# A change to a kernel

A Trainium2 kernel in raw Bass for eight cores. Each change is traced through the code before it is run; then its result is given, and at the end why.

## The inputs

From the reference program:

~~~python
kernel_name = 'mk_sandwich_d1_jaxref_2048_5f0d7f'
def setup_inputs(seed: int = 0):
    np.random.seed(seed)
    _w = jnp.asarray
    def _L0_attn_setup():
        import jax, jax.numpy as jnp
        import numpy as np
        import math
        D = 256
        N = 2048
        B = 8
        N_PLUS_1 = 2048
        key = jax.random.key(seed)
        k1, k2, k3, k4, k5 = jax.random.split(key, 5)
        scale = 1.0 / math.sqrt(D)
        return {'Z_in': jax.random.normal(k1, (B, D + 1, N), dtype=jnp.float32), 'A_l': jax.random.normal(k2, (D, D), dtype=jnp.float32) * scale, 'r_l': jax.random.normal(k3, (1,), dtype=jnp.float32), 'B_l': jax.random.normal(k4, (D, D), dtype=jnp.float32) * scale, 'C_l': jax.random.normal(k5, (D, D), dtype=jnp.float32) * scale}
    _L0_attn_in = _L0_attn_setup()
    def _L0_ffn_setup():
        import jax, jax.numpy as jnp
        import numpy as np
        HIDDEN = 2048
        INTER = 5632
        B, S = (2, 2048)
        def _ternary(key, shape):
            return jax.random.randint(key, shape, -1, 2).astype(jnp.float32)
        key = jax.random.key(seed)
        ks = jax.random.split(key, 7)
        x = jax.random.normal(ks[0], (B, S, HIDDEN), dtype=jnp.float32)
        gate_w = _ternary(ks[1], (INTER, HIDDEN))
        up_w = _ternary(ks[2], (INTER, HIDDEN))
        down_w = _ternary(ks[3], (HIDDEN, INTER))
        gate_s = jax.random.uniform(ks[4], (INTER,), minval=0.01, maxval=0.1, dtype=jnp.float32)
        up_s = jax.random.uniform(ks[5], (INTER,), minval=0.01, maxval=0.1, dtype=jnp.float32)
        down_s = jax.random.uniform(ks[6], (HIDDEN,), minval=0.01, maxval=0.1, dtype=jnp.float32)
        return {'x': x, 'gate_w': gate_w, 'up_w': up_w, 'down_w': down_w, 'gate_s': gate_s, 'up_s': up_s, 'down_s': down_s}
    _L0_ffn_in = _L0_ffn_setup()
    _d = {
        "L0_attn_Z_in": _L0_attn_in["Z_in"],
        "L0_attn_A_l": _L0_attn_in["A_l"],
        "L0_attn_r_l": _L0_attn_in["r_l"],
        "L0_attn_B_l": _L0_attn_in["B_l"],
        "L0_attn_C_l": _L0_attn_in["C_l"],
        "L0_ffn_gate_w": _L0_ffn_in["gate_w"],
        "L0_ffn_up_w": _L0_ffn_in["up_w"],
        "L0_ffn_down_w": _L0_ffn_in["down_w"],
        "L0_ffn_gate_s": _L0_ffn_in["gate_s"],
        "L0_ffn_up_s": _L0_ffn_in["up_s"],
        "L0_ffn_down_s": _L0_ffn_in["down_s"],
    }
    _x0 = _d["L0_attn_Z_in"]
    _d["L0_attn_Z_in"] = jax.random.normal(jax.random.fold_in(jax.random.key(seed), 1), (4, 2048, 2048), dtype=_x0.dtype)
    del _x0
    return _d
~~~

## The kernel

This version passes the check below. Parts that the changes do not touch are left out, as marked.

~~~python
from contextlib import ExitStack
import numpy as np
import ml_dtypes
import concourse.bass as bass
import concourse.mybir as mybir
from concourse.bass_utils import run_bass_kernel_spmd
F32 = mybir.dt.float32
BF16 = mybir.dt.bfloat16
AF = mybir.ActivationFunctionType
ALU = mybir.AluOpType
AX = mybir.AxisListType
P = 128
D = 2048
R = 1024
DT = R // P
NT = D // P
MQ = 512
NQ = D // MQ
J = 256
II = 5632
IT = II // P
HT = D // P
EPS = 1e-5
ORD = [2, 3, 0, 1, 4, 5, 6, 7]
BLKS = [6] * 6 + [8]
BASE = [sum(BLKS[:b]) for b in range(len(BLKS))]
NB = len(BLKS)
WS = 3
HS = 10
NM = IT
# ... lines 31 to 35 left out
PROD = {1: (A11, B11), 2: (A12, B21), 3: (S4, B22), 4: (A22, T4),
        5: (S1, T1), 6: (S2, T2), 7: (S3, T3)}
FULL, HEAD, REST = range(3)
COLS = (slice(0, MQ), slice(0, MQ - P), slice(MQ - P, MQ))
EARLY = 2
C_RL, C_MK, C_OM, C_LM, C_GS, C_US = 0, 1, 9, 17, 18, 62
C_N = 106
def build_nc():
    nc = bass.Bass("TRN2", target_bir_lowering=False,
                   dynamic_dma_scratch_size=4096)
    t_x = nc.dram_tensor("x", [R, D], F32, kind="ExternalInput")
    t_xf = nc.dram_tensor("xcol", [DT - 2, P, NT, P], F32, kind="ExternalInput")
    t_xtop = nc.dram_tensor("xtop", [J, D], F32, kind="ExternalInput")
    t_bc = nc.dram_tensor("bc", [P, 3, 2, J], F32, kind="ExternalInput")
    t_cpk = nc.dram_tensor("cpk", [P, C_N], F32, kind="ExternalInput")
    t_idm = nc.dram_tensor("idm", [P, 2, P], BF16, kind="ExternalInput")
    t_gu = nc.dram_tensor("gu", [NM, P, 4, R], F32, kind="ExternalInput")
    t_dw = nc.dram_tensor("dw", [2, IT, P, 2, MQ], F32, kind="ExternalInput")
    t_ds = nc.dram_tensor("dsr", [P, D], F32, kind="ExternalInput")
    t_y = nc.dram_tensor("y", [R, D], F32, kind="ExternalOutput")
    t_c21 = nc.dram_tensor("c21", [4, P, R], F32, kind="Internal")
    es = ExitStack()
    glob = ExitStack()
    def sb(name, shape, dtype=F32, stack=glob):
        return stack.enter_context(nc.sbuf_tensor(name, shape, dtype))
    cpk = sb("cpks", [P, C_N])
    idm = sb("idms", [P, 2, P], BF16)
    eps_c = sb("eps_c", [P, 1])
# ... lines 64 to 83 left out
    cN = sb("cN", [P, DT])
# ... lines 85 to 91 left out
    wsq = sb("wsq", [P, DT])
    vw = sb("vw", [P, DT])
    lnW = sb("lnW", [P, DT])
    rW = sb("rW", [P, DT])
    bW = sb("bW", [P, DT])
    nmW = sb("nmW", [P, DT])
    wpart = sb("wpart", [P, 2, NQ])
    qpart = sb("qpart", [P, 2, NQ])
    def views(size, *groups):
        out = []
        for group in groups:
            with ExitStack() as s:
                out.append([sb(n, sh, dt, s) for n, sh, dt in group])
        sb(f"hold{nc.sbuf_base}", [P, size // 4])
        return out
# ... lines 107 to 114 left out
     (x1r, junk, _, accl), (_, dwm), (_, wx, tmpe, wse)) = views(
# ... lines 116 to 130 left out
    ((xf, xT, xr), (wr, ws, sg, dwr, dS), (_, dwl), (_, dsB)) = views(
        70656,
        [("xf", [P, 3, NT, P], F32), ("xT", [P, 3, NT, P], BF16),
         ("xr", [P, 4, D], F32)],
        [("wr", [P, WS, 4, R], BF16), ("ws", [P, 2, 2, R], BF16),
         ("sg", [P, 4, MQ], BF16), ("dwr", [P, 2, 6, 2, MQ], BF16),
# ... lines 137 to 141 left out
    ps = psum.enter_context(nc.psum_tensor("ps", [P, 8, MQ], F32))
    GB = (6, 7)
    def t0_bank(k):
        return {5: 2, 6: 1}.get(k, k % 4)
    XT_D = (0, 1, 4, 5, 6, 7)
    def xc_by(i, nt=NT - 1):
        k = XT_D.index(i)
        return 4 * k + nt // 4 + 1
    def lt_by(i):
        return a_lt, 2 * i + 2
    def sem(name):
        return es.enter_context(nc.semaphore(name))
# ... lines 154 to 160 left out
    d_c, d_cl = sem("d_c"), sem("d_cl")
    d_ds, d_xo6, d_xo7 = sem("d_ds"), sem("d_xo6"), sem("d_xo7")
    d_ya = sem("d_ya")
    d_y = [sem(f"d_y{k}") for k in range(4)]
    d_xf = [sem(f"d_xf{s}") for s in range(3)]
    g_own, g_mu, p_mu, v_mb = (sem(n) for n in (
        "g_own", "g_mu", "p_mu", "v_mb"))
# ... lines 168 to 171 left out
    p_p, p_d = sem("p_p"), sem("p_d")
    v_eps, v_idle, v_own, v_mv, v_g, v_nb, v_xn, v_v, v_att = (
        sem(n) for n in ("v_eps", "v_idle", "v_own", "v_mv", "v_g", "v_nb",
                         "v_xn", "v_v", "v_att"))
    v_xt, v_st, v_nmu, v_ss, v_epi, v_va, v_x1, v_vb, v_ng = (
        sem(n) for n in ("v_xt", "v_st", "v_nmu", "v_ss", "v_epi", "v_va",
                         "v_x1", "v_vb", "v_ng"))
    v_ts, v_ws, v_j, v_h, v_a = (sem(n) for n in (
        "v_ts", "v_ws", "v_j", "v_h", "v_a"))
    v_w4, v_dt, v_ds = sem("v_w4"), sem("v_dt"), sem("v_ds")
    v_p, v_sc, v_vw, v_bw, v_st6, v_st7 = (sem(n) for n in (
        "v_p", "v_sc", "v_vw", "v_bw", "v_st6", "v_st7"))
    a_own, a_rx, a_xn, a_v, a_att, a_xt, a_amx, a_cast, a_sd = (
        sem(n) for n in ("a_own", "a_rx", "a_xn", "a_v", "a_att",
                         "a_xt", "a_amx", "a_cast", "a_sd"))
    a_sq1, a_rn, a_sq2, a_r2, a_lnf, a_s, a_c = (sem(n) for n in (
        "a_sq1", "a_rn", "a_sq2", "a_r2", "a_lnf", "a_s", "a_c"))
    a_sqw, a_rw, a_nrm = sem("a_sqw"), sem("a_rw"), sem("a_nrm")
    a_st = sem("a_st")
    ATT_A = [(0, 2, 3, 5, 7), (0, 2, 3, 5, 7), (0, 2, 4, 6), (0, 2, 4, 6)]
    def att_by(n):
        on_a = sum(p in ATT_A[q] for q in range(4) for p in range(8)
                   if 8 * q + p <= n)
        if n % 8 in ATT_A[n // 8]:
            return a_att, on_a
        return v_att, n + 1 - on_a + (n == 31)
    def pair_bank(n):
        q, p = n // 8, n % 8
        return (4, 6, 0)[n % 3 if q < 2 else (p + 1) % 2]
    MIX = [(0, 0), (0, 1), (0, 2), (1, 0), (1, 1), (0, 3), (1, 2), (1, 3)]
    MIX += [(i, q) for i in range(2, DT) for q in range(NQ)]
    MIX_N = {t: k + 1 for k, t in enumerate(MIX)}
# ... lines 204 to 206 left out
    P_EARLY = [(2, 1, FULL), (2, 2, FULL), (0, 1, FULL), (1, 1, FULL),
# ... lines 208 to 211 left out
    P_N = {t: i + 1 for i, t in enumerate(P_EARLY)}
    def pn(m, k, c=FULL):
        if (m, k, c) in P_N:
            return P_N[m, k, c]
        n = len(P_EARLY)
        if k in (1, 2):
            return n + 7 * (m - 3) + {1: 4, 2: 6}[k]
        n += 7 * (m - 2)
        if m == NM - 1:
            return n + {6: 1, 5: 2, 7: 3, 4: 4, 3: 5}[k]
        return n + {6: 1, 5: 2, 7: 3, 4: 5, 3: 7}[k]
    C_EARLY = [(0, 1, FULL), (1, 1, FULL), (0, 6, HEAD), (1, 6, HEAD),
               (2, 1, FULL), (0, 7, HEAD), (1, 7, HEAD), (0, 6, REST),
               (1, 6, REST), (0, 7, REST), (1, 7, REST)]
    C_N_EARLY = {t: i + 1 for i, t in enumerate(C_EARLY)}
    def cn(m, k, c=FULL):
        if (m, k, c) in C_N_EARLY:
            return C_N_EARLY[m, k, c]
        return len(C_EARLY) + 3 * (m - 2) + {1: 0, 6: 1, 7: 2}[k]
    def tmp_of(m, k):
        if m < EARLY or (m, k) == (EARLY, 1):
            return tmpe[:, 3 * m + {1: 0, 6: 1, 7: 2}[k], :]
        return tmp[:, (3 * (m - 2) + {1: 0, 6: 1, 7: 2}[k] - 1) % 4, :]
    J_EARLY = [(0, 2, FULL), (1, 2, FULL), (0, 7, HEAD), (1, 7, HEAD),
               (0, 3, HEAD), (1, 3, HEAD), (0, 7, REST), (1, 7, REST),
               (0, 3, REST), (1, 3, REST), (2, 2, FULL)]
    J_N = {t: i + 1 for i, t in enumerate(J_EARLY)}
    def jn(m, k, c=FULL):
        if (m, k, c) in J_N:
            return J_N[m, k, c]
        n = len(J_EARLY)
        if k == 2:
            return n + 3 * (m - 3) + 2
        n += 3 * (m - 2)
        if m == NM - 1:
            return n + {7: 1, 3: 2}[k]
        return n + {7: 1, 3: 3}[k]
    H_EARLY = [(0, 0, FULL), (1, 1, HEAD), (1, 0, HEAD), (0, 1, HEAD),
               (1, 1, REST), (1, 0, REST), (0, 1, REST)]
    H_N = {t: i + 1 for i, t in enumerate(H_EARLY)}
    def hn(gi, h, c=REST):
        if gi < 2:
            return H_N[gi, h, FULL if (gi, h) == (0, 0) else c]
        return len(H_EARLY) + 4 * (gi // 2 - 1) + {
            (0, 0): 1, (1, 1): 2, (1, 0): 3, (0, 1): 4}[(gi % 2, h)]
    def wn(m, k):
        return 3 * m + k
    TS = (T1, T2, T3, T4)
    def tn(i, t):
        return 4 * (i - 4) + TS.index(t) + 1
    def banks_of(m):
        if m < EARLY:
            return m, 2 + m
        r = 2 * (m - 2)
        return (4, 6, 7)[r % 3], (4, 6, 7)[(r + 1) % 3]
    def bank_2(m):
        return (6, 7)[m] if m < EARLY else 5
    def w_by(m):
        if m == 3:
            return d_wx, 16
        return d_w[m % WS], 16 * (m // WS + (0 if m % WS == 0 and m > 3 else 1))
    def w_of(m):
        return wx[:, :, :] if m == 3 else wr[:, m % WS, :, :]
    LI_H = {2: (0, 0), 7: (1, 1), 4: (1, 0), 3: (0, 1)}
    LAST = DT - 1
    LB = NB - 1
    def blk_of(gi):
        return next(k for k in range(NB) if gi < BASE[k] + BLKS[k])
    def w_at(m, k):
        if k == S4 and m < EARLY:
            return wse[:, m, :]
        if k in (S1, S4):
            return ws[:, m % 2, 0, :]
        if k == S2:
            return ws[:, m % 2, 1, :]
        return w_of(m)[:, k, :]
    def dw_row(gi, hc):
        k = gi - BASE[LB]
        t = dwl[:, k] if k < 6 else dwm[:, k - 6]
        return t[:, hc % 2, hc // 2, :]
    def unit(m):
        b = blk_of(m)
        n = m - BASE[b]
        return None if b == 0 or n > 3 else 4 * (b - 1) + n
    STEPS = ((A11, B11), (A12, B21), (S2, T2), (S1, T1), (S3, T3), (S4, B22),
             (A22, T4))
    UNITS = 4 * LB
    STEP_V = {0: 1, 1: 2, 2: 3, 3: 4, 4: 5, 5: 6}
    def row(tt, lo=0, hi=D):
        if tt < 4:
            t = acch[:, tt, lo:hi]
        elif hi - lo == D:
            return accl[:, :, tt - 4, :]
        else:
            t = accl[:, lo // R, tt - 4, lo % R:lo % R + hi - lo]
        return halves(t) if hi - lo == D else t
    def halves(t):
        return t.rearrange("p (d c) -> p d c", d=2)
    def sync(e):
        def load_x(i):
            dt = ORD[i]
            e.dma_start(xr[:, i % 4, :],
                        t_x.ap()[dt * P:(dt + 1) * P, :]).then_inc(
                            d_xl[i % 4], 16)
        def store_x1(i):
            dt = ORD[i]
            e.wait_ge(v_x1, i + 1)
            e.dma_start(t_y.ap()[dt * P:(dt + 1) * P, :],
                        xr[:, i % 4, :]).then_inc(d_sp[i], 16)
        for k, (lo, hi) in enumerate([(0, R), (R, D)]):
            for jt in range(2):
                e.dma_start(xr[:, 2 + jt, lo:hi],
                            t_xtop.ap()[jt * P:(jt + 1) * P, lo:hi]).then_inc(
                                d_xt[jt][k], 16)
        e.wait_ge(d_xt[0][1], 16)
        load_x(0)
        e.dma_start(idm[:, :, :], t_idm.ap()).then_inc(d_idm, 16)
        e.dma_start(cpk[:, :], t_cpk.ap()).then_inc(d_cpk, 16)
        load_x(1)
        def load_xf(k):
            if k >= 3:
                e.wait_ge(v_xc, xc_by(XT_D[k - 3]))
            e.dma_start(xf[:, k % 3, :, :], t_xf.ap()[k]).then_inc(
                d_xf[k % 3], 16)
        load_xf(0)
        e.dma_start(stg[:, 2, :, :], t_bc.ap()[:, 2]).then_inc(d_amx, 16)
        load_xf(1)
        e.wait_ge(v_xn, 4)
# ... lines 340 to 353 left out
        e.wait_ge(p_p, pn(NM - 3, 3))
        e.dma_start(dsB[:, :], t_ds.ap()).then_inc(d_ds, 16)
        e.wait_ge(p_p, pn(NM - 1, 3))
        e.wait_ge(d_sp[6], 16)
        e.dma_start(x1r[:, 0, :], t_y.ap()[6 * P:7 * P, :]).then_inc(d_xo6, 16)
        e.wait_ge(d_c, 16 * UNITS)
        e.dma_start(accl[:, 0, :, :],
                    t_c21.ap().rearrange("t p c -> p t c")).then_inc(d_cl, 16)
        e.wait_ge(d_sp[7], 16)
        e.dma_start(x1r[:, 1, :], t_y.ap()[7 * P:8 * P, :]).then_inc(d_xo7, 16)
        for k in range(2):
            e.wait_ge(v_st6, k + 1)
            e.dma_start(t_y.ap()[6 * P:7 * P, k * R:(k + 1) * R],
                        row(6, k * R, (k + 1) * R)).then_inc(d_y[k], 16)
        for k in range(4):
            ks = slice(k * MQ, (k + 1) * MQ)
            e.wait_ge(v_st7, k + 1)
            e.dma_start(t_y.ap()[7 * P:8 * P, ks],
                        row(7, k * MQ, (k + 1) * MQ)).then_inc(d_y[k], 16)
        e.wait_ge(d_ya, 96)
        for k in range(4):
            e.wait_ge(d_y[k], 32 if k < 2 else 16)
    def gpsimd(e):
        own = [0]
        def mine(ins):
            own[0] += 1
            ins.then_inc(g_own, 1)
        def settle():
            e.wait_ge(g_own, own[0])
        def split(i):
# ... lines 384 to 394 left out
            settle()
            e.tensor_tensor(lo, mur[:, :], mid, ALU.subtract).then_inc(g_mu, 1)
        def load_w(m):
            e.dma_start(w_of(m), t_gu.ap()[m]).then_inc(w_by(m)[0], 16)
        def next_w(m):
            e.wait_ge(v_w4, m + 1)
            e.wait_ge(p_p, pn(m, 4, REST if m < EARLY else FULL))
            load_w(m + 3)
        def load_dw(b, j, p):
            gi = BASE[b] + 2 * p
            e.dma_start(
                dwr[:, j, 2 * p:2 * p + 2, :, :],
                t_dw.ap()[j, gi:gi + 2].rearrange(
                    "t p d c -> p t d c")).then_inc(d_dw[j], 16)
        def load_row(k):
            dst = dwl[:, k] if k < 6 else dwm[:, k - 6]
            e.dma_start(dst, t_dw.ap()[:, BASE[LB] + k].rearrange(
                "j p d c -> p j d c")).then_inc(d_dl[k // 6], 16)
        e.wait_ge(d_xt[0][0], 16)
        e.dma_start(bcb[:, :, :, :], t_bc.ap()[:, 0:2]).then_inc(d_bc, 16)
        split(0)
        split(1)
# ... lines 417 to 430 left out
        for m in range(2, NM):
# ... lines 432 to 434 left out
            if b:
# ... lines 436 to 444 left out
                elif b < LB and n < 4:
                    e.wait_ge(p_d, 7 * (4 * b - 2))
                    if n == 2:
                        load_dw(b, 0, 0)
# ... lines 449 to 451 left out
                elif b == LB and n < 7:
                    e.wait_ge(p_d, 7 * (4 * b - 2) if n < 4 else 28 * b)
                    for k in {2: (0,), 3: (1,), 4: (), 5: (2, 3, 4),
                              6: (5, 6, 7)}[n]:
# ... lines 456 to 460 left out
            if u is not None:
# ... lines 462 to 467 left out
                else:
                    e.dma_start(dst, stage[:, :, :],
                                accum_op=ALU.add).then_inc(d_c, 16)
        for tt in range(6):
            e.wait_ge(a_nrm, tt + 1)
            e.wait_ge(d_sp[ORD.index(tt)], 16)
            e.dma_start(halves(t_y.ap()[tt * P:(tt + 1) * P, :]), row(tt),
                        accum_op=ALU.add).then_inc(d_ya, 16)
    def tensor(e):
        def idle(n):
            for _ in range(n):
                e.matmul(ps[:, 3, :], att[:, NT - 1, 0:P],
                         att[:, NT - 1, 0:MQ], start=True, stop=True)
# ... lines 481 to 544 left out
        def t0(i, q):
            for nt in range(NT):
                t0_mm(i, q, nt)
# ... lines 548 to 664 left out
        def down_step(u, k):
            b, j, tp = u // 4, u % 4 // 2, u % 2
            first = j == 0 and tp == 0
            if k == 0:
                if first:
                    e.wait_ge(v_h, hn(BASE[b] + 4, 0))
                if tp == 0:
                    e.wait_ge(d_dw[j], 48 * (b + 1))
# ... lines 673 to 677 left out
            elif k == 1:
                if first:
                    e.wait_ge(v_h, hn(BASE[b] + 5, 0))
                if u:
                    e.wait_ge(v_a, 6 * u)
                else:
                    e.wait_ge(v_h, hn(1, 0))
                    e.wait_ge(v_j, jn(1, 3, REST))
            else:
# ... lines 687 to 690 left out
                elif first and k == 4:
                    e.wait_ge(v_ds, 4 * (3 * b + 2) + 4)
                e.wait_ge(v_a, 6 * u + k - 1)
            ka, kb = STEPS[k]
            for z in range(2):
                lo = (2 * tp + z) * P
                for p in range(3):
# ... lines 698 to 711 left out
                    t = e.matmul(
                        ps[:, 2 * (k % 2) + z, :], lhs[:, at:at + P], rhs,
                        start=(k in (0, 1, 3) and p == 0), stop=(p == 2),
                        skip_group_check=True)
            t.then_inc(p_d, 1)
        def down_mm(tt, gi, hc, bk):
            return e.matmul(
                ps[:, bk, :], hdn[:, gi % HS, tt * P:(tt + 1) * P],
                dw_row(gi, hc),
                start=(gi == BASE[LB]), stop=(gi == IT - 1))
        def down_needs(gi, tt):
            e.wait_ge(v_h, hn(gi, tt // 4))
            if tt == 0 and gi == BASE[LB]:
                e.wait_ge(d_dl[0], 96)
            if tt == 0 and gi == IT - 2:
                e.wait_ge(d_dl[1], 32)
# ... lines 728 to 742 left out
        for nt in range(NT):
# ... lines 744 to 746 left out
            if nt == 11:
                v_mm(2, (2, 3))
        def spread(i, q, lo, nt):
            if nt < lo:
                return
            at = -(-(nt - lo) * NT // (NT - lo))
            to = -(-(nt + 1 - lo) * NT // (NT - lo))
            for k in range(at, to):
                t0_mm(i, q, k)
# ... lines 756 to 818 left out
        for m in range(2, NM):
            u = unit(m)
            for k, (mm, kk) in enumerate(((m, 6), (m, 5), (m, 7), (m + 1, 1),
# ... lines 822 to 824 left out
                if u is not None:
                    down_step(u, k)
        e.wait_ge(a_st, UNITS)
        e.wait_ge(v_a, 6 * UNITS)
        for gi in range(BASE[LB], BASE[LB] + 6):
            down_needs(gi, 0)
# ... lines 831 to 834 left out
        for gi in (IT - 2, IT - 1):
            down_needs(gi, 0)
            for hc in range(4):
                t = down_mm(0, gi, hc, hc)
        t.then_inc(p_d, 1)
        for tt in range(1, DT):
            for hc in range(4):
# ... lines 842 to 845 left out
                                (v_j, jn(NM - 1, 3)))[hc])
                elif tt == 2:
                    e.wait_ge(v_a, 6 * UNITS + 1)
                else:
                    e.wait_ge(v_p, 2 * (tt - 3) + hc // 2 + 1)
                for gi in range(BASE[LB], IT):
                    if tt == 4 and hc == 0:
                        down_needs(gi, tt)
                    t = down_mm(tt, gi, hc, bk)
                t.then_inc(p_d, 1)
    def vector(e):
        own = [0]
        def mine(ins):
            own[0] += 1
            ins.then_inc(v_own, 1)
        def settle():
            e.wait_ge(v_own, own[0])
        def chunk(i, c):
            if c == 0:
                e.wait_ge(d_xl[i % 4], 16 * (i // 4 + 1))
                if i > 0:
                    e.wait_ge(v_nmu, i)
            e.bn_stats(bn6[:, c, :],
                       xr[:, i % 4, c * MQ:(c + 1) * MQ]).then_inc(v_st, 1)
        def ends(i):
# ... lines 871 to 880 left out
            if dt < 2:
# ... lines 882 to 888 left out
                e.scalar_tensor_tensor(
                    sS[:, dt:dt + 1], cpk[:, C_MK + dt:C_MK + dt + 1], rl,
                    sS[:, dt:dt + 1], ALU.mult, ALU.add).then_inc(v_ss, 1)
            else:
                if i == 0:
                    e.wait_ge(d_cpk, 16)
                e.tensor_tensor(
                    sS[:, dt:dt + 1], cpk[:, C_MK + dt:C_MK + dt + 1], rl,
                    ALU.mult).then_inc(v_ss, 1)
        def v_out(q, banks):
            e.wait_ge(p_v, 2 * q + 2)
            e.tensor_copy(V[:, 1, q * MQ:(q + 1) * MQ],
                          ps[:, banks[1], :]).then_inc(v_v, 1)
        def att_out(n):
# ... lines 903 to 910 left out
            if n == 31:
                e.wait_ge(v_att, att_by(n)[1] - 1)
                e.tensor_scalar(att[:, NT - 1, D - 1:D], att[:, NT - 1, D - 1:D],
                                cpk[:, C_LM:C_LM + 1], None,
                                ALU.mult).then_inc(v_att, 1)
        def xt_out(i):
            e.wait_ge(p_xt, 2 * i - 2)
            src = ps[:, 6:8, :].rearrange("p b c -> p (b c)")
            e.tensor_copy(xT[:, i % 3, 8:16, :],
                          src.rearrange("p (k c) -> p k c", c=P)).then_inc(
                              v_xt, 1)
        def center(i, quarters=(0, 1, 2, 3)):
# ... lines 923 to 933 left out
            e.tensor_tensor(
                xT[:, i % 3, lo:lo + 4 * n, :],
                xf[:, k % 3, lo:lo + 4 * n, :],
                nmu.unsqueeze(1).broadcast_to([P, 4 * n, P]),
                ALU.add).then_inc(v_xc, n)
        def mean_out(k):
            e.wait_ge(p_mu, k + 1)
            e.tensor_copy(mub[:, k, :], ps[:, 3, 0:P]).then_inc(v_mb, 1)
# ... lines 942 to 955 left out
        def norm_a_sum(i):
            dt = ORD[i]
            c = slice(dt, dt + 1)
            e.wait_ge(v_epi, MIX_N[(i, 3)])
            mine(e.reduce_sum(m1s[:, c], nacc[:, dt, :], AX.X))
            settle()
            mine(e.scalar_tensor_tensor(
                va[:, c], m1s[:, c], -1.0 / (D * D), m1s[:, c],
                ALU.mult, ALU.mult))
        def norm_a_var(i):
            dt = ORD[i]
            c = slice(dt, dt + 1)
            e.wait_ge(a_sq1, SQ1_N[(i, 1)])
            mine(e.reduce_sum(q1s[:, c], sq1[:, dt, :], AX.X))
            settle()
            e.scalar_tensor_tensor(
                va[:, c], q1s[:, c], 1.0 / D, va[:, c],
                ALU.mult, ALU.add).then_inc(v_va, 1)
        def x1(i):
            dt = ORD[i]
            c = slice(dt, dt + 1)
            e.wait_ge(a_rn, i + 1)
            e.scalar_tensor_tensor(
                xr[:, i % 4, :], vp[:, i % 2, :], rN[:, c], xr[:, i % 4, :],
                ALU.mult, ALU.add, accum_out=s2a[:, c]).then_inc(v_x1, 1)
# ... lines 981 to 994 left out
        def norm_b_bias(i):
            dt = ORD[i]
            c = slice(dt, dt + 1)
            e.wait_ge(a_r2, i + 1)
            e.scalar_tensor_tensor(
                ng2[:, c], s2a[:, c], -1.0 / D, r2[:, c],
                ALU.mult, ALU.mult).then_inc(v_ng, 1)
# ... lines 1002 to 1014 left out
        def gated(gi, h, q, src, cols=FULL):
            if gi < HS:
                e.wait_ge(v_x1, min(7 + gi // 4, 8))
            else:
                e.wait_ge(p_d, 28 * (blk_of(gi - HS) + 1))
            e.wait_ge(a_s, hn(gi, h, cols))
            at = COLS[cols]
            e.scalar_tensor_tensor(
                hdn[:, gi % HS, h * MQ + at.start:h * MQ + at.stop], src,
                cpk[:, C_US + gi:C_US + gi + 1], sg[:, q, at],
                ALU.mult, ALU.mult).then_inc(v_h, 1)
# ... lines 1026 to 1043 left out
        def join(m, k, cols=FULL):
            a_bk, b_bk = banks_of(m)
            at = COLS[cols]
            src = {2: 1, 7: 7, 3: 6}[k]
            bk = bank_2(m) if k == 2 else b_bk
            e.wait_ge(p_p, pn(m, 5 if k == 7 else k, cols))
            e.wait_ge(a_c, cn(m, src, cols))
            e.tensor_tensor(tmp_of(m, src)[:, at], tmp_of(m, src)[:, at],
                            ps[:, bk, at], ALU.add).then_inc(v_j, 1)
        def gated_join(m, k, cols=FULL):
            if m % 2:
                li, h = LI_H[k]
                at = COLS[cols]
                e.wait_ge(v_j, jn(m, k, cols))
                gated(2 * (m // 2) + li, h, 2 * li + h,
                      tmp_of(m, {2: 1, 7: 7, 3: 6}[k])[:, at], cols)
        def gated_last(m, cols=FULL):
            e.wait_ge(p_p, pn(m, 4, cols))
            gated(2 * (m // 2) + 1, 0, 2,
                  ps[:, banks_of(m)[0], COLS[cols]], cols)
# ... lines 1064 to 1338 left out
        gated_join(NM - 1, 3)
        def add(tt, lo, hi):
            at = row(tt, lo, hi).rearrange("p (a b) -> p a b", b=MQ)
            e.wait_ge(p_d, 7 * UNITS + 1 + 4 * (tt - 1) + hi // MQ)
            bk = 4 * (tt % 2)
            e.tensor_tensor(at, at, ps[:, bk + lo // MQ:bk + hi // MQ, :],
                            ALU.add).then_inc(v_p, 1)
        def scale(tt, lo, hi):
            at = row(tt, lo, hi)
            n = hi // R if tt < LAST else hi // MQ
            k = n - 1
            e.wait_ge(v_p, 2 * (tt - 1) + n)
            e.scalar_tensor_tensor(
                at, at, 1.0, dsB[:, lo:hi], ALU.mult,
                ALU.mult, accum_out=wpart[:, tt % 2, k:k + 1]).then_inc(v_sc, 1)
        def means(tt):
            c = slice(tt, tt + 1)
            mine(e.tensor_scalar_mul(nmW[:, c], wsum[:, c], -1.0 / D))
            mine(e.scalar_tensor_tensor(
                vw[:, c], wsum[:, c], -1.0 / (D * D), wsum[:, c],
                ALU.mult, ALU.mult))
        def joined(tt):
            n = 4 if tt == LAST else 2
            e.wait_ge(v_sc, 1 + 2 * (tt - 1) + n)
            mine(e.reduce_sum(wsum[:, tt:tt + 1], wpart[:, tt % 2, 0:n], AX.X))
            settle()
            means(tt)
        def variance(tt):
            c = slice(tt, tt + 1)
            settle()
            e.scalar_tensor_tensor(
                vw[:, c], wsq[:, c], 1.0 / D, vw[:, c],
                ALU.mult, ALU.add).then_inc(v_vw, 1)
        def bias(tt):
            c = slice(tt, tt + 1)
            e.wait_ge(a_rw, tt + 1)
            e.scalar_tensor_tensor(
                bW[:, c], nmW[:, c], rW[:, c], cN[:, c],
                ALU.mult, ALU.add).then_inc(v_bw, 1)
        def sum_x1(tt, lo, hi):
            return e.tensor_tensor(
                row(tt, lo, hi), row(tt, lo, hi), x1r[:, tt - 6, lo:hi],
                ALU.add)
        first = acch[:, 0, :].rearrange("p (a b) -> p a b", b=MQ)
        e.wait_ge(p_d, 7 * UNITS + 1)
        e.wait_ge(v_a, 6 * UNITS)
        e.tensor_tensor(first, first, ps[:, 0:4, :], ALU.add).then_inc(v_a, 1)
        e.wait_ge(d_ds, 16)
        e.wait_ge(v_a, 6 * UNITS + 1)
        e.scalar_tensor_tensor(
            acch[:, 0, :], acch[:, 0, :], 1.0, dsB[:, :], ALU.mult, ALU.mult,
            accum_out=wsum[:, 0:1]).then_inc(v_sc, 1)
        e.wait_ge(v_sc, 1)
        means(0)
        for tt in range(1, LAST):
            if tt == 4:
                e.wait_ge(d_cl, 16)
            add(tt, 0, R)
            scale(tt, 0, R)
            e.wait_ge(a_sqw, tt)
            variance(tt - 1)
            add(tt, R, D)
            bias(tt - 1)
            scale(tt, R, D)
            joined(tt)
        for k in range(2):
            add(LAST, k * MQ, (k + 1) * MQ)
            scale(LAST, k * MQ, (k + 1) * MQ)
        e.wait_ge(a_sqw, 7)
        variance(6)
        add(LAST, R, R + MQ)
        scale(LAST, R, R + MQ)
        bias(6)
        add(LAST, R + MQ, D)
        scale(LAST, R + MQ, D)
        joined(LAST)
        e.wait_ge(a_nrm, 7)
        e.wait_ge(d_xo6, 16)
        sum_x1(6, 0, R).then_inc(v_st6, 1)
        e.wait_ge(a_sqw, 11)
        mine(e.reduce_sum(wsq[:, LAST:DT], qpart[:, LAST % 2, :], AX.X))
        variance(LAST)
        bias(LAST)
        e.wait_ge(a_nrm, 8)
        sum_x1(6, R, D).then_inc(v_st6, 1)
        for k in range(4):
            e.wait_ge(a_nrm, 9 + k)
            if k == 0:
                e.wait_ge(d_xo7, 16)
            sum_x1(7, k * MQ, (k + 1) * MQ).then_inc(v_st7, 1)
    def scalar(e):
        own = [0]
        def mine(ins):
            own[0] += 1
            ins.then_inc(a_own, 1)
        def settle():
            e.wait_ge(a_own, own[0])
        def v_out(q, banks):
            e.wait_ge(p_v, 2 * q + 1)
            e.copy(V[:, 0, q * MQ:(q + 1) * MQ],
                   ps[:, banks[0], :]).then_inc(a_v, 1)
        def att_out(n):
            q, p = n // 8, n % 8
            if p not in ATT_A[q]:
                return
            bk = pair_bank(n)
            e.wait_ge(p_s, n + 1)
            e.activation(att[:, 2 * p:2 * p + 2, q * MQ:(q + 1) * MQ],
                         ps[:, bk:bk + 2, :], AF.Relu).then_inc(a_att, 1)
        def cast(i, half):
            dt = ORD[i]
            hs = slice(half * R, (half + 1) * R)
            if half == 0:
                e.wait_ge(v_nmu, i + 1)
                if i == 3:
                    e.wait_ge(p_xt, 2)
            e.activation(pc[:, hs], xr[:, i % 4, hs], AF.Identity,
                         bias=nmu1[:, dt:dt + 1]).then_inc(a_cast, 1)
        def sd(i):
            c = slice(ORD[i], ORD[i] + 1)
            e.wait_ge(v_nmu, i + 1)
            mine(e.activation(lnt1[:, c], mv1[:, ORD[i], 1:2], AF.Ln,
                              bias=eps_c[:, :]))
            settle()
            e.activation(sd1[:, c], lnt1[:, c], AF.Exp,
                         scale=0.5).then_inc(a_sd, 1)
        def xt_out(i):
            e.wait_ge(p_xt, 2 * i - 3)
            src = ps[:, 4:6, :].rearrange("p b c -> p (b c)")
            e.copy(xT[:, i % 3, 0:8, :],
                   src.rearrange("p (k c) -> p k c", c=P)).then_inc(a_xt, 1)
        def lt_out(i, g):
            b = 2 if (i, g) == (6, 0) else 6 if i == LAST else 4 + 2 * g
            dt = ORD[i]
            o = (dt % 4) * P
            c = 2 * (dt // 4) + g
            e.wait_ge(p_lt, 2 * i + g + 1)
            e.copy(bop[:, c, :, o:o + P],
                   ps[:, b:b + 2, :].rearrange(
                       "p b (k c) -> p (b k) c", c=P)).then_inc(a_lt, 1)
        def square1(i, half):
            dt = ORD[i]
            hs = slice(half * R, (half + 1) * R)
            e.wait_ge(v_epi, MIX_N[(i, 2 * half + 1)])
            if i >= 2:
                e.wait_ge(p_lt, 2 * i - 2)
            e.activation(lc[:, i % 2, hs], vp[:, i % 2, hs], AF.Square,
                         accum_out=sq1[:, dt, half:half + 1]).then_inc(
                             a_sq1, 1)
        def norm_a(i):
            c = slice(ORD[i], ORD[i] + 1)
            e.wait_ge(v_va, i + 1)
            mine(e.activation(lnA[:, c], va[:, c], AF.Ln, bias=e1[:, c]))
            settle()
            e.activation(rN[:, c], lnA[:, c], AF.Exp,
                         scale=-0.5).then_inc(a_rn, 1)
        def square2(i):
            c = slice(ORD[i], ORD[i] + 1)
            e.wait_ge(v_x1, i + 1)
            e.wait_ge(a_sq1, SQ1_N[(i, 1)])
            e.activation(lc[:, i % 2, :], xr[:, i % 4, :], AF.Square,
                         accum_out=q2a[:, c]).then_inc(a_sq2, 1)
        def norm_b(i):
            c = slice(ORD[i], ORD[i] + 1)
            e.wait_ge(v_vb, i + 1)
            mine(e.activation(lnB[:, c], vb[:, c], AF.Ln, bias=eps_c[:, :]))
            settle()
            e.activation(r2[:, c], lnB[:, c], AF.Exp,
                         scale=-0.5).then_inc(a_r2, 1)
            e.wait_ge(v_ng, i + 1)
            e.activation(lc[:, i % 2, :], xr[:, i % 4, :], AF.Identity,
                         scale=r2[:, c], bias=ng2[:, c]).then_inc(a_lnf, 1)
        def silu(gi, h, q, src, cols=FULL):
            if gi >= 2:
                e.wait_ge(v_h, hn(gi - 2, h))
            e.activation(sg[:, q, COLS[cols]], src, AF.Silu,
                         scale=cpk[:, C_GS + gi:C_GS + gi + 1]).then_inc(a_s, 1)
        def take(m, k, cols=FULL):
            at = COLS[cols]
            e.wait_ge(p_p, pn(m, k, cols))
            if cn(m, k) > len(C_EARLY) + 4:
                n = 3 * (m - 2) + {1: 0, 6: 1, 7: 2}[k] - 4
                m0, k0 = 2 + n // 3, (2, 3, 7)[n % 3]
                li, h = LI_H[k0]
                gi = 2 * (m0 // 2) + li
                e.wait_ge(v_h if m0 % 2 else a_s, hn(gi, h))
            e.copy(tmp_of(m, k)[:, at],
                   ps[:, banks_of(m)[0], at]).then_inc(a_c, 1)
        def joined(m, k, cols=FULL):
            if m % 2 == 0:
                li, h = LI_H[k]
                e.wait_ge(v_j, jn(m, k, cols))
                silu(2 * (m // 2) + li, h, 2 * li + h,
                     tmp_of(m, {2: 1, 7: 7, 3: 6}[k])[:, COLS[cols]], cols)
        def silu_last(m, cols=FULL):
            e.wait_ge(p_p, pn(m, 4, cols))
            silu(2 * (m // 2) + 1, 0, 2,
                 ps[:, banks_of(m)[0], COLS[cols]], cols)
# ... lines 1537 to 1544 left out
        for q in range(NQ):
            qs = slice(q * MQ, (q + 1) * MQ)
            e.activation(Xn[:, 1, qs], xr[:, 3, qs], AF.Identity,
                         scale=rx[:, 1:2], bias=nbx[:, :]).then_inc(a_xn, 1)
            if q == 1:
                v_out(0, (0, 1))
# ... lines 1551 to 1554 left out
        for p in range(8):
# ... lines 1556 to 1558 left out
            elif p == 6:
                e.wait_ge(d_amx, 16)
                e.copy(amixb[:, :, :], stg[:, 2, :, :]).then_inc(a_amx, 1)
        for p in range(8):
            att_out(16 + p)
# ... lines 1564 to 1625 left out
        for m in range(2, NM):
# ... lines 1627 to 1636 left out
            if u is not None:
                e.wait_ge(p_d, 7 * u + 7)
                if u:
                    e.wait_ge(d_c, 16 * u)
                e.copy(stage[:, :, :], ps[:, 0:2, :]).then_inc(a_st, 1)
        def squares(tt, k):
            ks = slice(0, D) if k is None else slice(k * MQ, (k + 1) * MQ)
            s = wsq[:, tt:tt + 1] if k is None else qpart[:, tt % 2, k:k + 1]
            e.wait_ge(v_sc, 1 + 2 * tt if k is None else 2 * tt + k)
            if tt:
                e.wait_ge(a_sqw, tt + (k or 0))
            e.activation(halves(junk[:, :]) if k is None else junk[:, ks],
                         row(tt, ks.start, ks.stop), AF.Square,
                         accum_out=s).then_inc(a_sqw, 1)
        def rstd(tt):
            c = slice(tt, tt + 1)
            e.wait_ge(v_vw, tt + 1)
            mine(e.activation(lnW[:, c], vw[:, c], AF.Ln, bias=eps_c[:, :]))
            settle()
            e.activation(rW[:, c], lnW[:, c], AF.Exp,
                         scale=-0.5).then_inc(a_rw, 1)
        def normed(tt, k):
            c = slice(tt, tt + 1)
            ks = slice(0, D) if k is None else slice(k * MQ, (k + 1) * MQ)
            e.wait_ge(v_bw, tt + 1)
            e.activation(row(tt, ks.start, ks.stop),
                         row(tt, ks.start, ks.stop), AF.Identity,
                         scale=rW[:, c], bias=bW[:, c]).then_inc(a_nrm, 1)
        squares(0, None)
        for tt in range(1, LAST):
            rstd(tt - 1)
            normed(tt - 1, None)
            squares(tt, None)
        def normed_half(k):
            c = slice(6, 7)
            at = row(6, k * R, (k + 1) * R)
            e.wait_ge(v_bw, 7)
            e.activation(at, at, AF.Identity, scale=rW[:, c],
                         bias=bW[:, c]).then_inc(a_nrm, 1)
        squares(LAST, 0)
        squares(LAST, 1)
        rstd(6)
        squares(LAST, 2)
        normed_half(0)
        squares(LAST, 3)
        normed_half(1)
        rstd(LAST)
        for k in range(4):
            normed(LAST, k)
    with nc.Block() as blk:
        blk.sync(sync)
        blk.gpsimd(gpsimd)
# ... lines 1689 to 1695 left out
def kernel(L0_attn_Z_in, L0_attn_A_l, L0_attn_r_l, L0_attn_B_l, L0_attn_C_l,
# ... lines 1697 to 1699 left out
    Z = np.asarray(L0_attn_Z_in, dtype=f32)
# ... lines 1701 to 1710 left out
    def pack_w(w):
        return w.T.reshape(HT, P, IT, P).transpose(2, 1, 0, 3).reshape(
            IT, P, D)
    def two(m):
        return m.reshape(2, P, J).transpose(1, 0, 2)
# ... lines 1716 to 1758 left out
~~~

## The check

Each version is built for the chip and then run in the instruction-level simulator with its race detector on. The run must end, and the outputs must be finite and agree with the reference within bounds. A version can fail by a data race, a semaphore race, a deadlock, NaN or inf, wrong values, a read of memory that it has not written, or a refusal by the build. The simulator fills memory that was never written with NaN and refuses most reads of bytes that still belong to an earlier tile.

## Change 1, to the kernel above

~~~diff
--- before.py
+++ after.py
@@ -97,6 +97,8 @@
     nmW = sb("nmW", [P, DT])
     wpart = sb("wpart", [P, 2, NQ])
     qpart = sb("qpart", [P, 2, NQ])
+    qsum = sb("qsum", [P, 1])
+    qeps = sb("qeps", [P, 2])
     def views(size, *groups):
         out = []
         for group in groups:
@@ -161,7 +163,7 @@
     d_c, d_cl = sem("d_c"), sem("d_cl")
     d_ds, d_xo6, d_xo7 = sem("d_ds"), sem("d_xo6"), sem("d_xo7")
     d_ya = sem("d_ya")
-    d_y = [sem(f"d_y{k}") for k in range(4)]
+    d_y = sem("d_y")
     d_xf = [sem(f"d_xf{s}") for s in range(3)]
     g_own, g_mu, p_mu, v_mb = (sem(n) for n in (
         "g_own", "g_mu", "p_mu", "v_mb"))
@@ -179,14 +181,16 @@
     v_ts, v_ws, v_j, v_h, v_a = (sem(n) for n in (
         "v_ts", "v_ws", "v_j", "v_h", "v_a"))
     v_w4, v_dt, v_ds = sem("v_w4"), sem("v_dt"), sem("v_ds")
-    v_p, v_sc, v_vw, v_bw, v_st6, v_st7 = (sem(n) for n in (
-        "v_p", "v_sc", "v_vw", "v_bw", "v_st6", "v_st7"))
+    v_p, v_sc, v_vw, v_n6, v_n7, v_fin = (sem(n) for n in (
+        "v_p", "v_sc", "v_vw", "v_n6", "v_n7", "v_fin"))
     a_own, a_rx, a_xn, a_v, a_att, a_xt, a_amx, a_cast, a_sd = (
         sem(n) for n in ("a_own", "a_rx", "a_xn", "a_v", "a_att",
                          "a_xt", "a_amx", "a_cast", "a_sd"))
     a_sq1, a_rn, a_sq2, a_r2, a_lnf, a_s, a_c = (sem(n) for n in (
         "a_sq1", "a_rn", "a_sq2", "a_r2", "a_lnf", "a_s", "a_c"))
-    a_sqw, a_rw, a_nrm = sem("a_sqw"), sem("a_rw"), sem("a_nrm")
+    a_sqw, a_rw, a_bw, a_nrm = (sem(n) for n in (
+        "a_sqw", "a_rw", "a_bw", "a_nrm"))
+    a_seed = sem("a_seed")
     a_st = sem("a_st")
     ATT_A = [(0, 2, 3, 5, 7), (0, 2, 3, 5, 7), (0, 2, 4, 6), (0, 2, 4, 6)]
     def att_by(n):
@@ -274,6 +278,9 @@
         return wx[:, :, :] if m == 3 else wr[:, m % WS, :, :]
     LI_H = {2: (0, 0), 7: (1, 1), 4: (1, 0), 3: (0, 1)}
     LAST = DT - 1
+    PIECES = ((0, R), (R, 3 * MQ), (3 * MQ, D))
+    FINAL = ((6, 0, R), (6, R, D), (LAST, 3 * MQ, D), (LAST, 0, MQ), (LAST, MQ, R),
+             (LAST, R, 3 * MQ))
     LB = NB - 1
     def blk_of(gi):
         return next(k for k in range(NB) if gi < BASE[k] + BLKS[k])
@@ -361,18 +368,12 @@
                     t_c21.ap().rearrange("t p c -> p t c")).then_inc(d_cl, 16)
         e.wait_ge(d_sp[7], 16)
         e.dma_start(x1r[:, 1, :], t_y.ap()[7 * P:8 * P, :]).then_inc(d_xo7, 16)
-        for k in range(2):
-            e.wait_ge(v_st6, k + 1)
-            e.dma_start(t_y.ap()[6 * P:7 * P, k * R:(k + 1) * R],
-                        row(6, k * R, (k + 1) * R)).then_inc(d_y[k], 16)
-        for k in range(4):
-            ks = slice(k * MQ, (k + 1) * MQ)
-            e.wait_ge(v_st7, k + 1)
-            e.dma_start(t_y.ap()[7 * P:8 * P, ks],
-                        row(7, k * MQ, (k + 1) * MQ)).then_inc(d_y[k], 16)
+        for n, (tt, lo, hi) in enumerate(FINAL):
+            e.wait_ge(v_fin, n + 1)
+            e.dma_start(t_y.ap()[tt * P:(tt + 1) * P, lo:hi],
+                        row(tt, lo, hi)).then_inc(d_y, 16)
         e.wait_ge(d_ya, 96)
-        for k in range(4):
-            e.wait_ge(d_y[k], 32 if k < 2 else 16)
+        e.wait_ge(d_y, 16 * len(FINAL))
     def gpsimd(e):
         own = [0]
         def mine(ins):
@@ -718,7 +719,9 @@
             return e.matmul(
                 ps[:, bk, :], hdn[:, gi % HS, tt * P:(tt + 1) * P],
                 dw_row(gi, hc),
-                start=(gi == BASE[LB]), stop=(gi == IT - 1))
+                start=(gi == BASE[LB] and not (tt == LAST and hc > 1)),
+                stop=(gi == IT - 1),
+                skip_group_check=(tt == LAST and hc > 1))
         def down_needs(gi, tt):
             e.wait_ge(v_h, hn(gi, tt // 4))
             if tt == 0 and gi == BASE[LB]:
@@ -846,6 +849,8 @@
                                 (v_j, jn(NM - 1, 3)))[hc])
                 elif tt == 2:
                     e.wait_ge(v_a, 6 * UNITS + 1)
+                elif tt == LAST and hc > 1:
+                    e.wait_ge(a_seed, hc - 1)
                 else:
                     e.wait_ge(v_p, 2 * (tt - 3) + hc // 2 + 1)
                 for gi in range(BASE[LB], IT):
@@ -1345,12 +1350,18 @@
                             ALU.add).then_inc(v_p, 1)
         def scale(tt, lo, hi):
             at = row(tt, lo, hi)
-            n = hi // R if tt < LAST else hi // MQ
-            k = n - 1
-            e.wait_ge(v_p, 2 * (tt - 1) + n)
+            k = hi // R - 1
+            e.wait_ge(v_p, 2 * (tt - 1) + k + 1)
             e.scalar_tensor_tensor(
                 at, at, 1.0, dsB[:, lo:hi], ALU.mult,
                 ALU.mult, accum_out=wpart[:, tt % 2, k:k + 1]).then_inc(v_sc, 1)
+        def scale_seeded(k):
+            lo, hi = PIECES[k]
+            e.wait_ge(p_d, 7 * UNITS + 1 + 4 * (LAST - 1) + hi // MQ)
+            e.scalar_tensor_tensor(
+                row(LAST, lo, hi), ps[:, 4 + lo // MQ, :], 1.0, dsB[:, lo:hi],
+                ALU.mult, ALU.mult,
+                accum_out=wpart[:, LAST % 2, k:k + 1]).then_inc(v_sc, 1)
         def means(tt):
             c = slice(tt, tt + 1)
             mine(e.tensor_scalar_mul(nmW[:, c], wsum[:, c], -1.0 / D))
@@ -1358,27 +1369,39 @@
                 vw[:, c], wsum[:, c], -1.0 / (D * D), wsum[:, c],
                 ALU.mult, ALU.mult))
         def joined(tt):
-            n = 4 if tt == LAST else 2
+            n = 3 if tt == LAST else 2
             e.wait_ge(v_sc, 1 + 2 * (tt - 1) + n)
             mine(e.reduce_sum(wsum[:, tt:tt + 1], wpart[:, tt % 2, 0:n], AX.X))
             settle()
             means(tt)
-        def variance(tt):
+        def known_squares(tt):
+            j = tt % 2
+            part = qpart[:, j, 0:1]
+            if tt == LAST:
+                e.wait_ge(a_sqw, 2 * tt + 1)
+                mine(e.tensor_tensor(qsum[:, :], part, qpart[:, j, 1:2],
+                                     ALU.add))
+                settle()
+                part = qsum[:, :]
+            else:
+                e.wait_ge(a_sqw, 2 * tt)
+            mine(e.tensor_scalar(qeps[:, j:j + 1], part, 1.0 / D, EPS,
+                                 ALU.mult, ALU.add))
+        def offset(tt):
             c = slice(tt, tt + 1)
             settle()
-            e.scalar_tensor_tensor(
-                vw[:, c], wsq[:, c], 1.0 / D, vw[:, c],
-                ALU.mult, ALU.add).then_inc(v_vw, 1)
-        def bias(tt):
+            e.tensor_tensor(vw[:, c], vw[:, c], qeps[:, tt % 2:tt % 2 + 1],
+                            ALU.add).then_inc(v_vw, 1)
+        def normed(tt, lo, hi, done):
             c = slice(tt, tt + 1)
-            e.wait_ge(a_rw, tt + 1)
-            e.scalar_tensor_tensor(
-                bW[:, c], nmW[:, c], rW[:, c], cN[:, c],
-                ALU.mult, ALU.add).then_inc(v_bw, 1)
+            at = row(tt, lo, hi)
+            e.wait_ge(a_bw, tt + 1)
+            e.tensor_scalar(at, at, rW[:, c], bW[:, c],
+                            ALU.mult, ALU.add).then_inc(done, 1)
         def sum_x1(tt, lo, hi):
-            return e.tensor_tensor(
-                row(tt, lo, hi), row(tt, lo, hi), x1r[:, tt - 6, lo:hi],
-                ALU.add)
+            at = row(tt, lo, hi)
+            e.tensor_tensor(at, at, x1r[:, tt - 6, lo:hi], ALU.add).then_inc(
+                v_fin, 1)
         first = acch[:, 0, :].rearrange("p (a b) -> p a b", b=MQ)
         e.wait_ge(p_d, 7 * UNITS + 1)
         e.wait_ge(v_a, 6 * UNITS)
@@ -1390,42 +1413,38 @@
             accum_out=wsum[:, 0:1]).then_inc(v_sc, 1)
         e.wait_ge(v_sc, 1)
         means(0)
+        settle()
+        e.tensor_scalar(vw[:, 0:1], vw[:, 0:1], EPS, None, ALU.add).then_inc(
+            v_vw, 1)
         for tt in range(1, LAST):
             if tt == 4:
                 e.wait_ge(d_cl, 16)
-            add(tt, 0, R)
-            scale(tt, 0, R)
-            e.wait_ge(a_sqw, tt)
-            variance(tt - 1)
-            add(tt, R, D)
-            bias(tt - 1)
-            scale(tt, R, D)
+            for lo, hi in ((0, R), (R, D)):
+                add(tt, lo, hi)
+                scale(tt, lo, hi)
+            known_squares(tt)
             joined(tt)
-        for k in range(2):
-            add(LAST, k * MQ, (k + 1) * MQ)
-            scale(LAST, k * MQ, (k + 1) * MQ)
-        e.wait_ge(a_sqw, 7)
-        variance(6)
-        add(LAST, R, R + MQ)
-        scale(LAST, R, R + MQ)
-        bias(6)
-        add(LAST, R + MQ, D)
-        scale(LAST, R + MQ, D)
+            offset(tt)
+        add(LAST, 0, R)
+        scale(LAST, 0, R)
+        scale_seeded(1)
+        e.wait_ge(d_xo6, 16)
+        e.wait_ge(a_nrm, 7)
+        sum_x1(6, 0, R)
+        scale_seeded(2)
         joined(LAST)
-        e.wait_ge(a_nrm, 7)
-        e.wait_ge(d_xo6, 16)
-        sum_x1(6, 0, R).then_inc(v_st6, 1)
-        e.wait_ge(a_sqw, 11)
-        mine(e.reduce_sum(wsq[:, LAST:DT], qpart[:, LAST % 2, :], AX.X))
-        variance(LAST)
-        bias(LAST)
-        e.wait_ge(a_nrm, 8)
-        sum_x1(6, R, D).then_inc(v_st6, 1)
-        for k in range(4):
-            e.wait_ge(a_nrm, 9 + k)
-            if k == 0:
-                e.wait_ge(d_xo7, 16)
-            sum_x1(7, k * MQ, (k + 1) * MQ).then_inc(v_st7, 1)
+        known_squares(LAST)
+        offset(LAST)
+        normed(6, R, D, v_n6)
+        e.wait_ge(v_n6, 1)
+        sum_x1(6, R, D)
+        normed(LAST, 3 * MQ, D, v_n7)
+        e.wait_ge(d_xo7, 16)
+        e.wait_ge(v_n7, 1)
+        sum_x1(LAST, 3 * MQ, D)
+        for k in range(3):
+            e.wait_ge(a_nrm, 8 + k)
+            sum_x1(LAST, k * MQ, (k + 1) * MQ)
     def scalar(e):
         own = [0]
         def mine(ins):
@@ -1640,49 +1659,60 @@
                     e.wait_ge(d_c, 16 * u)
                 e.copy(stage[:, :, :], ps[:, 0:2, :]).then_inc(a_st, 1)
         def squares(tt, k):
-            ks = slice(0, D) if k is None else slice(k * MQ, (k + 1) * MQ)
-            s = wsq[:, tt:tt + 1] if k is None else qpart[:, tt % 2, k:k + 1]
-            e.wait_ge(v_sc, 1 + 2 * tt if k is None else 2 * tt + k)
-            if tt:
-                e.wait_ge(a_sqw, tt + (k or 0))
-            e.activation(halves(junk[:, :]) if k is None else junk[:, ks],
-                         row(tt, ks.start, ks.stop), AF.Square,
-                         accum_out=s).then_inc(a_sqw, 1)
+            lo, hi = PIECES[k] if tt == LAST else (k * R, (k + 1) * R)
+            e.wait_ge(v_sc, 2 * tt + k)
+            e.wait_ge(a_sqw, 2 * tt + k - 1)
+            e.activation(junk[:, lo:hi], row(tt, lo, hi), AF.Square,
+                         accum_out=qpart[:, tt % 2, k:k + 1]).then_inc(
+                             a_sqw, 1)
         def rstd(tt):
             c = slice(tt, tt + 1)
+            part = wsq[:, 0:1]
+            if tt:
+                n = 2 if tt == LAST else 1
+                part = qpart[:, tt % 2, n:n + 1]
+            e.wait_ge(a_sqw, 2 * tt + (2 if tt == LAST else 1))
             e.wait_ge(v_vw, tt + 1)
-            mine(e.activation(lnW[:, c], vw[:, c], AF.Ln, bias=eps_c[:, :]))
+            mine(e.activation(lnW[:, c], part, AF.Ln, scale=1.0 / D,
+                              bias=vw[:, c]))
             settle()
             e.activation(rW[:, c], lnW[:, c], AF.Exp,
                          scale=-0.5).then_inc(a_rw, 1)
-        def normed(tt, k):
+            e.wait_ge(a_rw, tt + 1)
+            e.activation(bW[:, c], nmW[:, c], AF.Identity, scale=rW[:, c],
+                         bias=cN[:, c]).then_inc(a_bw, 1)
+        def normed(tt, lo, hi):
             c = slice(tt, tt + 1)
-            ks = slice(0, D) if k is None else slice(k * MQ, (k + 1) * MQ)
-            e.wait_ge(v_bw, tt + 1)
-            e.activation(row(tt, ks.start, ks.stop),
-                         row(tt, ks.start, ks.stop), AF.Identity,
-                         scale=rW[:, c], bias=bW[:, c]).then_inc(a_nrm, 1)
-        squares(0, None)
-        for tt in range(1, LAST):
-            rstd(tt - 1)
-            normed(tt - 1, None)
-            squares(tt, None)
-        def normed_half(k):
-            c = slice(6, 7)
-            at = row(6, k * R, (k + 1) * R)
-            e.wait_ge(v_bw, 7)
+            at = row(tt, lo, hi)
+            e.wait_ge(a_bw, tt + 1)
             e.activation(at, at, AF.Identity, scale=rW[:, c],
                          bias=bW[:, c]).then_inc(a_nrm, 1)
-        squares(LAST, 0)
-        squares(LAST, 1)
+        def seed(k):
+            e.wait_ge(v_a, 6 * UNITS)
+            e.wait_ge(v_p, 10)
+            e.copy(ps[:, 4 + k, :],
+                   row(LAST, k * MQ, (k + 1) * MQ)).then_inc(a_seed, 1)
+        e.wait_ge(v_sc, 1)
+        e.activation(halves(junk[:, :]), row(0), AF.Square,
+                     accum_out=wsq[:, 0:1]).then_inc(a_sqw, 1)
+        rstd(0)
+        normed(0, 0, D)
+        for tt in range(1, 6):
+            squares(tt, 0)
+            squares(tt, 1)
+            rstd(tt)
+            normed(tt, 0, D)
+        squares(6, 0)
+        seed(2)
+        seed(3)
+        squares(6, 1)
         rstd(6)
-        squares(LAST, 2)
-        normed_half(0)
-        squares(LAST, 3)
-        normed_half(1)
+        normed(6, 0, R)
+        for k in range(3):
+            squares(LAST, k)
         rstd(LAST)
-        for k in range(4):
-            normed(LAST, k)
+        for k in range(3):
+            normed(LAST, k * MQ, (k + 1) * MQ)
     with nc.Block() as blk:
         blk.sync(sync)
         blk.gpsimd(gpsimd)
~~~

### Trace

**1. The diff in order.**
- SBUF: adds `qsum` [P,1] and `qeps` [P,2].
- Semaphores: four `d_y` become one. `v_bw`, `v_st6`, `v_st7` give way to `v_n6`, `v_n7`, `v_fin`. `a_bw` and `a_seed` are new.
- Tables: `PIECES` and `FINAL`.
- sync: six stores driven by `v_fin`, one wait on `d_y`.
- tensor: row 7, `hc` 2 and 3 (banks 6, 7) run without `start` and wait on `a_seed`.
- vector: `scale` indexing, `scale_seeded`, `known_squares`, `offset`, `normed`, a new tail order.
- scalar: squares in pieces, `rstd` folds the last part in and forms `bW`, `seed` writes PSUM, a new order.

**2. Resources.** Semaphores fall by three, then rise by two (`a_bw`, `a_seed`), and three names replace three. The SBUF growth is 12 bytes per partition before padding. The total cannot be formed from the printed lines, and the growth is small.

**3. Counts of `v_sc` and `v_p`.** Row 0 gives `v_sc` 1. Row 1 gives 2 and 3, row 3 gives 6 and 7, row 6 gives 12 and 13. Row 7 gives 14, 15, 16. `squares(tt, k)` waits for `2 * tt + k`: 2 and 3, 12 and 13, then 14, 15, 16. `joined(7)` waits for 1+12+3 = 16. For `v_p`, row 1 gives 1, 2 and row 6 gives 11, 12; `add(LAST, 0, R)` gives 13. `scale(7, 0, R)` has k = 0 and waits for 13. All match.

**4. Count of `a_sqw`.** Row 0 gives 1, row tt gives 2tt and 2tt+1, row 7 gives 14, 15, 16. `squares(1,0)` waits for 1 and `squares(7,2)` for 15, which also orders the `junk` writes. `known_squares(3)` waits for 6, the first half. `known_squares(7)` waits for 15, so pieces 0 and 1 are in. `rstd(7)` waits for 16 and reads column 2. For rows 1 to 6 it waits for 2tt+1 and reads column 1.

**5. Variance arithmetic.** `means` leaves minus mean squared in `vw`. `offset` adds part/D + EPS. `Ln` then takes the last part times 1/D plus `vw`, which is the full variance plus EPS. Row 0 adds EPS only and uses all of `wsq[:, 0:1]`. Row 7 sums pieces 0 and 1 in `qsum`, with piece 2 in `Ln`; `PIECES` covers 1024+512+512 = 2048. Each part is counted once. The [P,1] fp32 bias is legal.

**6. Can `qeps` or `qpart` be overwritten early?** `known_squares(tt)` reuses the column of tt-2. Its wait on `a_sqw` follows scalar `squares(tt, 0)`, issued after `rstd(tt-1)` waited for `v_vw` ≥ tt, which includes `offset(tt-2)`. `squares(tt, 0)` overwrites `qpart` column 0 only after `v_sc` ≥ 2tt, and vector had by then settled `known_squares(tt-2)`. Column 1 is read by scalar `rstd(tt-2)`, which settled. In `offset`, `settle()` covers `qeps`, `vw` and `nmW`, and the `v_vw` wait carries them to scalar. This closes.

**7. `bW` on scalar.** `rstd` waits for `a_rw` ≥ tt+1 before reading `rW`. `cN` now has a scalar reader. Its writer is in left-out lines, so its direct ordering cannot be quoted. The old reader was vector `bias`, itself after a `settle()`, and the scalar read also follows vector's `settle()` through `v_vw`. No printed line shows a fault.

**8. The seed: who used banks 6 and 7?** Row 5 used bank base 4*(5%2) = 4. Its adds give `v_p` 9 and 10, and `seed` waits for 10, so matmuls and reads of banks 6 and 7 are over. Row 6 uses banks 0 to 3. Row 7 `hc` 0 and 1 wait for `v_p` 9 and write banks 4 and 5, other banks than the seed's. Scalar writes fp32 to PSUM, which is legal. `hc` 2 waits for `a_seed` 1 and `hc` 3 for 2, matching `seed(2)` and `seed(3)`.

**9. Does the seed survive a matmul without `start`?** The Trainium skill, page "PSUM — Partial Sum Buffer", states that scalar writes leave the written bits alone, and a nonzero seed is safe only where the bit is set. It warns that a clear bit overwrites the seed. The last group in banks 6 and 7 is row 5: its first matmul has `start=True` and covers all 512 columns and 128 partitions, setting every bit. Nothing clears a bank's bits between. The 8 matmuls of row 7 therefore add. `stop` has no effect on the bits, and `skip_group_check` is set on these, as in `down_step`.

**10. What the seed reads.** `row(7, 1024, 1536)` is `accl[:, 1, 3, 0:512]`. The `d_cl` load writes only `accl[:, 0]`. Half 1 is covered by `v_a` ≥ 6*UNITS, awaited in `seed`. Vector overwrites this piece in `scale_seeded(1)` after `p_d` = 7*UNITS+1+24+3, a matmul that itself waited for `a_seed` 1. Piece 2 uses +4, bank 7 and `a_seed` 2. Operand shapes are [P,512] throughout, and only one tensor input is in PSUM.

**11. Is there a cycle?** Scalar reaches the seeds after `squares(6,0)`, needing `v_sc` 12. Tensor row 6 needs only `v_p` 7 and 8. Vector in row 6 then waits for `a_sqw` 12, already given by `squares(6,0)`. Vector's `sum_x1(6,0,R)` waits for `a_nrm` 7; scalar supplies it after `rstd(6)`, which needs `a_sqw` 13 and `v_vw` 7, both available before row 7. `known_squares(7)` needs `squares(7,1)`, with `v_sc` 15 already given; `squares(7,2)` needs 16, also already given. No cycle appears.

**12. Tail normalisation.** `a_nrm`: rows 0 to 5 give 1 to 6, row 6 first half gives 7, row 7 gives 8, 9, 10; vector waits for 8+k. Vector `normed(6, R, D)` waits for `a_bw` 7, and scalar waited for `a_sqw` 13 first, so its squares reading that half are done. The row 7 last quarter waits for `a_bw` 8, behind `a_sqw` 16. `v_n6` and `v_n7` stand before the in-place sums. `rW` and `bW` are both fp32 pointer scalars.

**13. Stores.** The `v_fin` order is (6,0,R), (6,R,D), (7,3MQ,D), then quarters 0, 1, 2, which equals `FINAL`. The only `d_y` wait is for 96 = 6*16, the full sum, so a partial engine count cannot meet it. `d_xo6` and `d_xo7` stand before the first use of each `x1r` row. gpsimd still stores rows 0 to 5 on `a_nrm` 1 to 6.

**14. Weighing.** No fault was found. The riskiest access is the accumulation onto the scalar-written seed in banks 6 and 7; `start` in row 5 together with `e.wait_ge(a_seed, hc - 1)` closes it. What remains open is the unseen `cN` write and the unseen SBUF total. The forecast is a pass.

Verdict before the run: it passes the check (chance of passing: 87 in 100).

### Result

The version passed the check. It also gave the right result on a Trainium2 chip.

## Why change 1 passed

A near version deadlocked:

~~~text
DeadlockException: Deadlock detected!
simulate(): machine quiescent with 5 timeline(s) still parked — deadlock:
  Core 0: ACT is stuck at I-1538 (EventSemaphore, just before kernel.py:1676): a_sqw (Sem200) is 16 and must be >= 17. Everything found on this core that adds to it has run; ACT I-1537 (Activation, kernel.py:1665) is the last in program order.
  Core 0: SP is stuck at I-110 (EventSemaphore, just before kernel.py:373): v_fin (Sem183) is 2 and must be >= 3. DVE I-3966 (TensorTensor, kernel.py:1403) would add 1, but comes 4 instructions after I-3962, where DVE is stuck; 3 more instructions would add to it.
[cut]
~~~

From that version to this one:

~~~diff
--- before.py
+++ after.py
@@ -1379,5 +1379,5 @@
             part = qpart[:, j, 0:1]
             if tt == LAST:
-                e.wait_ge(a_sqw, 2 * tt + 2)
+                e.wait_ge(a_sqw, 2 * tt + 1)
                 mine(e.tensor_tensor(qsum[:, :], part, qpart[:, j, 1:2],
                                      ALU.add))
@@ -1672,5 +1672,5 @@
                 n = 2 if tt == LAST else 1
                 part = qpart[:, tt % 2, n:n + 1]
-            e.wait_ge(a_sqw, 17 if tt == LAST else 2 * tt + 1)
+            e.wait_ge(a_sqw, 2 * tt + (2 if tt == LAST else 1))
             e.wait_ge(v_vw, tt + 1)
             mine(e.activation(lnW[:, c], part, AF.Ln, scale=1.0 / D,
~~~

Two places could break: the count on `a_sqw`, and the seed that row 7 adds onto.

Scalar increments `a_sqw` once for row 0, twice for each of rows 1 to 6, and three times for row 7: 1 + 12 + 3 = 16. `rstd(LAST)` waits for `2 * tt + 2` = 16, exactly the last piece. The near version waited for 17 there. Its message reads "a_sqw (Sem200) is 16 and must be >= 17", with every increment already run. SP stood at `v_fin` 2 because DVE was stuck, likely in `normed(LAST, 3 * MQ, D, v_n7)` on `a_bw` 8, which that `rstd` alone supplies. The other changed line, `known_squares(LAST)`, waited for 16, which is reachable, so it did not hang; the 15 it now waits for is what pieces 0 and 1 need. The rule, from code and message: a wait may not exceed all increments that can precede it.

The seed holds because row 5's `start` matmul set the written bits of banks 6 and 7, scalar writes leave them alone (the Trainium skill, "PSUM — Partial Sum Buffer"), and `e.wait_ge(a_seed, hc - 1)` puts the matmuls after the copy. A run without that wait: not run.

The trace in hindsight. The forecast was right. Step 4 decided it: it counted 14, 15, 16 for row 7 and matched 16 against `rstd(7)`, the wait that the near version had at 17. Steps 8 to 10 closed the seed, and step 11 the order between engines. Step 7 rested on the left-out write of `cN`, and step 8 on a bank assignment in tensor that is partly left out; step 2 left the SBUF total open. The pass, in the simulator and separately on the chip, settles that the build had room and that no fault showed from `cN` or the banks.

To carry over. When a kernel splits its reductions into a different number of pieces, recount every increment of the semaphore up to the last wait and compare each threshold with that total. Where a matmul without `start` adds onto a seed that ScalarE wrote, also find the earlier matmul that left the written bits set.
